# Input-load waits of the first LayerNorm split into shares, and the lead of the row-max pieces in the rotary attention pipeline retimed

A Trainium2 kernel in raw Bass, reviewed for correctness before it was run.

## The reference

~~~python
import numpy as np
import jax
import jax.numpy as jnp
def _softmax(x, axis=-1):
    return jax.nn.softmax(x, axis=axis)
def _gelu(x):
    return jax.nn.gelu(x, approximate=True)
def _silu(x):
    return jax.nn.silu(x)
def _sigmoid(x):
    return jax.nn.sigmoid(x)
def _layernorm(x, axis=-1, eps=1e-05):
    m = jnp.mean(x, axis=axis, keepdims=True)
    v = jnp.var(x, axis=axis, keepdims=True)
    return (x - m) / jnp.sqrt(v + eps)
def _scatter_add(tgt, idx, src, axis=0):
    return tgt.at[idx].add(src)
def _segment_sum(src, seg, n):
    return jax.ops.segment_sum(src, seg, n)
kernel_name = 'mk_hybrid_d1_jaxref_r8_0824bc'
def setup_inputs(seed: int=0):
    np.random.seed(seed)
    _w = jnp.asarray
    def _L0_attn_a_setup():
        import jax, jax.numpy as jnp
        import numpy as np
        NEG_INF = -1e+30
        def rotary_pos_emb(x):
            B, T, H, D = x.shape
            exponents = (jnp.arange(0, D, 2)[:D // 2] // D).astype(jnp.float32)
            freqs = 1.0 / jnp.power(jnp.float32(1000.0), exponents)
            theta = jnp.arange(T, dtype=jnp.float32)[:, None] * freqs[None, :]
            cos = jnp.cos(theta)[None, :, None, :]
            sin = jnp.sin(theta)[None, :, None, :]
            xr = x.astype(jnp.float32).reshape(B, T, H, D // 2, 2)
            x0, x1 = (xr[..., 0], xr[..., 1])
            out = jnp.stack([x0 * cos - x1 * sin, x0 * sin + x1 * cos], axis=-1)
            return out.reshape(B, T, H, D).astype(x.dtype)
        def attention_fwd(x, wq, wk, wv, wo, n_heads=32):
            B, T, C = x.shape
            hd = C // n_heads
            xq = (x @ wq.T).reshape(B, T, n_heads, hd)
            xk = (x @ wk.T).reshape(B, T, n_heads, hd)
            xv = (x @ wv.T).reshape(B, T, n_heads, hd)
            xq = rotary_pos_emb(xq)
            xk = rotary_pos_emb(xk)
            scale = hd ** (-0.5)
            scores = jnp.einsum('bqhd,bkhd->bhqk', xq, xk) * scale
            causal = jnp.tril(jnp.ones((T, T), dtype=bool))
            scores = jnp.where(causal[None, None], scores, NEG_INF)
            probs = jax.nn.softmax(scores.astype(jnp.float32), axis=-1).astype(xq.dtype)
            out = jnp.einsum('bhqk,bkhd->bqhd', probs, xv).reshape(B, T, C)
            return out @ wo.T
        key = jax.random.key(seed)
        ks = jax.random.split(key, 5)
        B, T, C = (2, 256, 512)
        s = 0.02
        return {'x': jax.random.normal(ks[0], (B, T, C), jnp.float32), 'wq': jax.random.normal(ks[1], (C, C), jnp.float32) * s, 'wk': jax.random.normal(ks[2], (C, C), jnp.float32) * s, 'wv': jax.random.normal(ks[3], (C, C), jnp.float32) * s, 'wo': jax.random.normal(ks[4], (C, C), jnp.float32) * s}
    _L0_attn_a_in = _L0_attn_a_setup()
    def _L0_attn_b_setup():
        import jax, jax.numpy as jnp
        import numpy as np
        import math
        B, S, DM = (1, 256, 512)
        H, HKV, HD = (32, 8, 128)
        EPS = 1e-06
        NEG_INF = -1e+30
        def _alibi_slopes(n_heads: int) -> np.ndarray:
            start = 2 ** (-2 ** (-(math.log2(n_heads) - 3)))
            return np.array([start * start ** i for i in range(n_heads)], dtype=np.float32)
        def _rmsnorm(t, w):
            tf = t.astype(jnp.float32)
            inv = jax.lax.rsqrt(jnp.mean(tf * tf, axis=-1, keepdims=True) + EPS)
            return (tf * inv * w).astype(t.dtype)
        key = jax.random.key(seed)
        ks = jax.random.split(key, 5)
        std = 0.02
        return {'x': jax.random.normal(ks[0], (B, S, DM), dtype=jnp.float32), 'Wq': jax.random.normal(ks[1], (H * HD, DM), dtype=jnp.float32) * std, 'Wk': jax.random.normal(ks[2], (HKV * HD, DM), dtype=jnp.float32) * std, 'Wv': jax.random.normal(ks[3], (HKV * HD, DM), dtype=jnp.float32) * std, 'Wo': jax.random.normal(ks[4], (H * HD, DM), dtype=jnp.float32).T * (std / math.sqrt(2 * 32)), 'q_norm_w': jnp.ones((HD,), dtype=jnp.float32), 'k_norm_w': jnp.ones((HD,), dtype=jnp.float32)}
    _L0_attn_b_in = _L0_attn_b_setup()
    def _L0_ffn_setup():
        import jax, jax.numpy as jnp
        import numpy as np
        B, S, D, O, E, R = (2, 512, 512, 512, 8, 16)
        TOP_K = 2
        SCALING = 32.0 / 16.0
        key = jax.random.key(seed)
        k = jax.random.split(key, 6)
        x = jax.random.normal(k[0], (B, S, D), dtype=jnp.float32)
        W_base = jax.random.normal(k[1], (O, D), dtype=jnp.float32) * 0.02
        b_base = jax.random.normal(k[2], (O,), dtype=jnp.float32) * 0.02
        W_router = jax.random.normal(k[3], (E, D), dtype=jnp.float32) * 0.01
        lora_A = jax.random.normal(k[4], (E, R, D), dtype=jnp.float32) * (1.0 / np.sqrt(D))
        lora_B = jax.random.normal(k[5], (E, O, R), dtype=jnp.float32) * 0.02
        return {'x': x, 'W_base': W_base, 'b_base': b_base, 'W_router': W_router, 'lora_A': lora_A, 'lora_B': lora_B}
    _L0_ffn_in = _L0_ffn_setup()
    _d = {'L0_attn_a_x': _L0_attn_a_in['x'], 'L0_attn_a_wq': _L0_attn_a_in['wq'], 'L0_attn_a_wk': _L0_attn_a_in['wk'], 'L0_attn_a_wv': _L0_attn_a_in['wv'], 'L0_attn_a_wo': _L0_attn_a_in['wo'], 'L0_attn_b_Wq': _L0_attn_b_in['Wq'], 'L0_attn_b_Wk': _L0_attn_b_in['Wk'], 'L0_attn_b_Wv': _L0_attn_b_in['Wv'], 'L0_attn_b_Wo': _L0_attn_b_in['Wo'], 'L0_attn_b_q_norm_w': _L0_attn_b_in['q_norm_w'], 'L0_attn_b_k_norm_w': _L0_attn_b_in['k_norm_w'], 'L0_ffn_W_base': _L0_ffn_in['W_base'], 'L0_ffn_b_base': _L0_ffn_in['b_base'], 'L0_ffn_W_router': _L0_ffn_in['W_router'], 'L0_ffn_lora_A': _L0_ffn_in['lora_A'], 'L0_ffn_lora_B': _L0_ffn_in['lora_B']}
    _x0 = _d['L0_attn_a_x']
    _d['L0_attn_a_x'] = jax.random.normal(jax.random.fold_in(jax.random.key(seed), 1), (1, 1024, 512), dtype=_x0.dtype)
    del _x0
    return _d
def reference(L0_attn_a_x, L0_attn_a_wq, L0_attn_a_wk, L0_attn_a_wv, L0_attn_a_wo, L0_attn_b_Wq, L0_attn_b_Wk, L0_attn_b_Wv, L0_attn_b_Wo, L0_attn_b_q_norm_w, L0_attn_b_k_norm_w, L0_ffn_W_base, L0_ffn_b_base, L0_ffn_W_router, L0_ffn_lora_A, L0_ffn_lora_B):
    def _L0_attn_a_ref(x, wq, wk, wv, wo):
        import jax, jax.numpy as jnp
        import numpy as np
        NEG_INF = -1e+30
        def rotary_pos_emb(x):
            B, T, H, D = x.shape
            exponents = (jnp.arange(0, D, 2)[:D // 2] // D).astype(jnp.float32)
            freqs = 1.0 / jnp.power(jnp.float32(1000.0), exponents)
            theta = jnp.arange(T, dtype=jnp.float32)[:, None] * freqs[None, :]
            cos = jnp.cos(theta)[None, :, None, :]
            sin = jnp.sin(theta)[None, :, None, :]
            xr = x.astype(jnp.float32).reshape(B, T, H, D // 2, 2)
            x0, x1 = (xr[..., 0], xr[..., 1])
            out = jnp.stack([x0 * cos - x1 * sin, x0 * sin + x1 * cos], axis=-1)
            return out.reshape(B, T, H, D).astype(x.dtype)
        def attention_fwd(x, wq, wk, wv, wo, n_heads=32):
            B, T, C = x.shape
            hd = C // n_heads
            xq = (x @ wq.T).reshape(B, T, n_heads, hd)
            xk = (x @ wk.T).reshape(B, T, n_heads, hd)
            xv = (x @ wv.T).reshape(B, T, n_heads, hd)
            xq = rotary_pos_emb(xq)
            xk = rotary_pos_emb(xk)
            scale = hd ** (-0.5)
            scores = jnp.einsum('bqhd,bkhd->bhqk', xq, xk) * scale
            causal = jnp.tril(jnp.ones((T, T), dtype=bool))
            scores = jnp.where(causal[None, None], scores, NEG_INF)
            probs = jax.nn.softmax(scores.astype(jnp.float32), axis=-1).astype(xq.dtype)
            out = jnp.einsum('bhqk,bkhd->bqhd', probs, xv).reshape(B, T, C)
            return out @ wo.T
        return attention_fwd(x, wq, wk, wv, wo)
    def _L0_attn_b_ref(x, Wq, Wk, Wv, Wo, q_norm_w, k_norm_w):
        import jax, jax.numpy as jnp
        import numpy as np
        import math
        B, S, DM = (1, 256, 512)
        H, HKV, HD = (32, 8, 128)
        EPS = 1e-06
        NEG_INF = -1e+30
        def _alibi_slopes(n_heads: int) -> np.ndarray:
            start = 2 ** (-2 ** (-(math.log2(n_heads) - 3)))
            return np.array([start * start ** i for i in range(n_heads)], dtype=np.float32)
        def _rmsnorm(t, w):
            tf = t.astype(jnp.float32)
            inv = jax.lax.rsqrt(jnp.mean(tf * tf, axis=-1, keepdims=True) + EPS)
            return (tf * inv * w).astype(t.dtype)
        b, s, _ = x.shape
        G = H // HKV
        q = (x @ Wq.T).reshape(b, s, H, HD).transpose(0, 2, 1, 3)
        k = (x @ Wk.T).reshape(b, s, HKV, HD).transpose(0, 2, 1, 3)
        v = (x @ Wv.T).reshape(b, s, HKV, HD).transpose(0, 2, 1, 3)
        q = _rmsnorm(q, q_norm_w)
        k = _rmsnorm(k, k_norm_w)
        qg = q.reshape(b, HKV, G, s, HD)
        scores = jnp.einsum('bkgqd,bksd->bkgqs', qg, k) / math.sqrt(HD)
        slopes = jnp.asarray(_alibi_slopes(H)).reshape(HKV, G)
        pos = jnp.arange(s, dtype=jnp.float32)
        rel = pos[None, :] - pos[:, None]
        bias = jnp.where(rel > 0, NEG_INF, slopes[:, :, None, None] * rel)
        attn = jax.nn.softmax(scores + bias[None], axis=-1)
        out = jnp.einsum('bkgqs,bksd->bkgqd', attn, v)
        out = out.reshape(b, H, s, HD).transpose(0, 2, 1, 3).reshape(b, s, H * HD)
        return out @ Wo.T
    def _L0_ffn_ref(x, W_base, b_base, W_router, lora_A, lora_B):
        import jax, jax.numpy as jnp
        import numpy as np
        B, S, D, O, E, R = (2, 512, 512, 512, 8, 16)
        TOP_K = 2
        SCALING = 32.0 / 16.0
        d = x.shape[-1]
        n_experts = W_router.shape[0]
        xf = x.reshape(-1, d)
        logits = xf @ W_router.T
        probs = jax.nn.softmax(logits, axis=-1)
        topk_p, topk_i = jax.lax.top_k(probs, TOP_K)
        topk_p = topk_p / jnp.sum(topk_p, axis=-1, keepdims=True)
        w = jnp.sum(jax.nn.one_hot(topk_i, n_experts, dtype=xf.dtype) * topk_p[..., None], axis=1)
        h = jnp.einsum('td,erd->ter', xf, lora_A)
        lora_out = jnp.einsum('ter,eor,te->to', h, lora_B, w) * SCALING
        base = x @ W_base.T + b_base
        return base + lora_out.reshape(x.shape[:-1] + (W_base.shape[0],))
    x = L0_attn_a_x
    x = x + _L0_attn_a_ref(_layernorm(x, axis=-1), L0_attn_a_wq, L0_attn_a_wk, L0_attn_a_wv, L0_attn_a_wo)
    x = x + _L0_ffn_ref(_layernorm(x, axis=-1), L0_ffn_W_base, L0_ffn_b_base, L0_ffn_W_router, L0_ffn_lora_A, L0_ffn_lora_B)
    x = x + _L0_attn_b_ref(_layernorm(x, axis=-1), L0_attn_b_Wq, L0_attn_b_Wk, L0_attn_b_Wv, L0_attn_b_Wo, L0_attn_b_q_norm_w, L0_attn_b_k_norm_w)
    x = x + _L0_ffn_ref(_layernorm(x, axis=-1), L0_ffn_W_base, L0_ffn_b_base, L0_ffn_W_router, L0_ffn_lora_A, L0_ffn_lora_B)
    return x
_drawn_inputs = setup_inputs
def setup_inputs(seed=0):
    import zlib
    import numpy as np
    out = dict(_drawn_inputs(seed))
    spreads = {'L0_attn_b_q_norm_w': (1.0, 0.6), 'L0_attn_b_k_norm_w': (1.0, 0.6)}
    factors = {'L0_attn_a_wq': 7.298,
     'L0_attn_a_wk': 6.664,
     'L0_attn_a_wv': 2.704,
     'L0_attn_a_wo': 2.744,
     'L0_attn_b_Wq': 3.403,
     'L0_attn_b_Wk': 3.346}
    for name, (base, spread) in spreads.items():
        noise = np.random.default_rng([zlib.crc32(name.encode()), seed]).standard_normal(out[name].shape)
        drawn = base * np.exp(spread * noise) if base else spread * noise
        out[name] = jnp.asarray(drawn.astype(out[name].dtype))
    for name, factor in factors.items():
        out[name] = (out[name] * factor).astype(out[name].dtype)
    return out
~~~

## The kernel before

This version passed the check below.

Parts that the change does not touch are left out, as marked.

~~~python
from contextlib import ExitStack
import numpy as np
import concourse.bass as bass
from concourse import mybir
F32 = mybir.dt.float32
F32R = mybir.dt.float32r
BF16 = mybir.dt.bfloat16
U32 = mybir.dt.uint32
ALU = mybir.AluOpType
ACT = mybir.ActivationFunctionType
AX = mybir.AxisListType
P = 128
T = 1024
C = 512
NT = T // P
KC = C // P
W = 512
LN_EPS = 1e-5
HA, DA = 32, 16
GA = 4
NGA = HA // GA
HB, KVB, DB = 32, 8, 128
GB = HB // KVB
RMS_EPS = 1e-6
NE, NR = 8, 16
ER = NE * NR
SCALING = 32.0 / 16.0
NEG = -1e30
SLIDE = T - P
# ... lines 30 to 33 left out
    return [(0, min(w, W))] + ([(W, w)] if w > W else [])
def groups_before_b(u):
    return sum(len(key_groups(v % NT)) for v in range(u))
def three_pass(pe, out, lhs, rhs, start, stop):
    (lh, ll), (rh, rl) = lhs, rhs
    pe.matmul(out, lh, rh, start=start, stop=False)
    pe.matmul(out, lh, rl, start=False, stop=False)
    return pe.matmul(out, ll, rh, start=False, stop=stop)
def start_at_one(sp, semaphores):
    for s in semaphores.values():
        sp.sem_inc(s, 1)
ROTARY_CREDITED = ("piece_scored", "piece_max", "link", "max_turned", "max_out", "scored", "exped", "mixed",
                   "rows_out", "rows_turned", "recip_done", "heads_out", "v4_ready")
ALIBI_CREDITED = ("split", "split_high", "split_o", "projected", "squared", "ms_ready", "rms_ready", "v_high",
                  "scaled", "qk_turned", "qk_high", "qk_low", "bias_ready", "scored", "shifted", "exped",
                  "recip_done", "turned", "pt_high", "pt_low", "mixed", "o_out",
                  "o_high", "o_low", "out_done", "added")
def take_stats(dve, stats, x, i):
    tile, done = stats
    dve.bn_stats(tile[:, i, :], x[:, i, :]).then_inc(done, 1)
class LayerNorm:
    def __init__(self, nc, ctx, own, tag, x, xt_h, xt_l, weights, const, ps, banks=(4, 5, 6), apart=False,
                 stats=None):
        def sb(name, shape, dt=F32):
            return own.enter_context(nc.sbuf_tensor(f"{tag}_{name}", shape, dt))
        def sem(name):
            return ctx.enter_context(nc.semaphore(f"{tag}_{name}"))
        self.x, self.xt_h, self.xt_l, self.weights, self.const = x, xt_h, xt_l, weights, const
        self.apart = apart
        self.stats_given = stats is not None
        self.bank = [ps[:, b, :] for b in banks]
        self.stats, self.stats_done = stats or (sb("stats", [P, NT, 6]), sem("stats_done"))
        self.mean_var = sb("mean_var", [P, NT, 2])
        self.var_eps = sb("var_eps", [P, NT])
        self.rstd = sb("rstd", [P, NT])
        self.xn = sb("xn", [P, len(banks), C])
        self.raw = [sb(f"raw{k}", [P, src.shape[-1]]) for k, (src, _, _) in enumerate(weights)]
        self.raw_in = [sem(f"raw_in{k}") for k in range(len(weights) if apart else 1)]
        self.w_high = sem("w_high")
        self.w_low = sem("w_low")
        self.var_ready = sem("var_ready")
        self.rstd_ready = sem("rstd_ready")
        self.xn_ready = sem("xn_ready")
        self.transposed = sem("transposed")
        self.high_done = sem("high_done")
        self.low_done = sem("low_done")
    def load_weights(self, sp):
        for k, (src, _, _) in enumerate(self.weights):
            sp.dma_start(self.raw[k][:, :], src).then_inc(self.raw_in[k if self.apart else 0], 16)
    def on_vector(self, dve):
        x, xn, mean_var, rstd = self.x, self.xn, self.mean_var, self.rstd
        if not self.stats_given:
            for i in range(NT):
                take_stats(dve, (self.stats, self.stats_done), x, i)
        for i in range(NT):
            dve.wait_ge(self.stats_done, i + 1)
            dve.bn_aggr(mean_var[:, i, :], self.stats[:, i, :]).then_inc(self.stats_done, 1)
        dve.wait_ge(self.stats_done, 2 * NT)
        dve.tensor_scalar(self.var_eps[:, :], mean_var[:, :, 1], LN_EPS, None, ALU.add).then_inc(self.var_ready, 1)
        dve.wait_ge(self.rstd_ready, 1)
        nb = len(self.bank)
        for i in range(NT + 2):
            if i < NT:
                if i >= nb:
                    dve.wait_ge(self.transposed, i - nb + 1)
                dve.tensor_scalar(xn[:, i % nb, :], x[:, i, :], mean_var[:, i, 0:1], rstd[:, i:i + 1],
                                  ALU.subtract, ALU.mult).then_inc(self.xn_ready, 1)
            if i >= 2:
                j = i - 2
                dve.wait_ge(self.high_done, j + 1)
                dve.tensor_tensor(self.xt_l[:, :, j * P:(j + 1) * P],
                                  self.bank[j % nb].rearrange("p (k t) -> p k t", k=KC),
                                  self.xt_h[:, :, j * P:(j + 1) * P].bitcast(F32), ALU.subtract).then_inc(self.low_done, 1)
    def on_pool(self, pool):
        for k, (_, high, low) in enumerate(self.weights):
            if k == 0:
                pool.wait_ge(self.var_ready, 1)
                pool.tensor_tensor(self.rstd[:, :], self.var_eps[:, :], self.const["neg_half"][:, 0:NT],
                                   ALU.pow).then_inc(self.rstd_ready, 1)
            pool.wait_ge(self.w_high, k + 1)
            pool.tensor_tensor(low, self.raw[k][:, :], high.bitcast(F32), ALU.subtract).then_inc(self.w_low, 1)
    def turn(self, pe, i):
        pe.wait_ge(self.xn_ready, i + 1)
        nb = len(self.bank)
        if i >= nb:
            pe.wait_ge(self.low_done, i - nb + 1)
        for k in range(KC):
            last = pe.transpose(self.bank[i % nb][:, k * P:(k + 1) * P], self.xn[:, i % nb, k * P:(k + 1) * P],
                                self.const["ident"][:, :])
        last.then_inc(self.transposed, 1)
    def split_weights(self, act, first=0, end=None):
        for k in list(range(len(self.weights)))[first:end]:
            high = self.weights[k][1]
            if self.apart:
                act.wait_ge(self.raw_in[k], 16)
            elif k == 0:
                act.wait_ge(self.raw_in[0], 16 * len(self.weights))
            act.copy(high, self.raw[k][:, :]).then_inc(self.w_high, 1)
    def take(self, act, i):
        act.wait_ge(self.transposed, i + 1)
        act.copy(self.xt_h[:, :, i * P:(i + 1) * P],
                 self.bank[i % len(self.bank)].rearrange("p (k t) -> p k t", k=KC)).then_inc(self.high_done, 1)
def layer_norm_block(nc, ctx, tag, x, xt_h, xt_l, weights, credited, const, ps, **options):
    with ExitStack() as own:
        norm = LayerNorm(nc, ctx, own, tag, x, xt_h, xt_l, weights, const, ps, **options)
        block = own.enter_context(nc.Block())
        @block.sync
# ... lines 141 to 144 left out
        def _(dve):
            norm.on_vector(dve)
        @block.gpsimd
        def _(pool):
# ... lines 149 to 158 left out
def rotary_projection_block(nc, ctx, norm, xt_h, xt_l, w_h, w_l, v_all, credited, const, ps, parts_dram, x_in):
    def sem(name):
        return ctx.enter_context(nc.semaphore(f"pa_{name}"))
    with ExitStack() as own:
        def sb(name, shape, dt=F32):
            return own.enter_context(nc.sbuf_tensor(f"pa_{name}", shape, dt))
# ... lines 165 to 181 left out
        def take_part(eng, copy, done, i, a):
            n = 3 * i + a
            eng.wait_ge(transposed, n + 1)
            if i % 2 == 0 and i >= 4:
                eng.wait_ge(stored[i // 2 % 2], 16 * 6 * (i // 4))
            copy(stage[:, i // 2 % 2, a, :, (i % 2) * P:(i % 2 + 1) * P],
# ... lines 188 to 224 left out
                pe.wait_ge(low_done, i + 1)
                for a in range(3):
                    n = 3 * i + a
                    if a == 2:
                        pe.wait_ge(staged_dve, i + 1)
                    elif i >= 1:
                        pe.wait_ge(staged_act, 2 * i - 1 + a)
                    for m in range(2 * KC):
                        last = pe.transpose(ps[:, 6 + n % 2, m * 64:(m + 1) * 64].bitcast(BF16),
                                            part[:, i % 2, a, m * P:(m + 1) * P], const["ident_bf"][:, :])
                    last.then_inc(transposed, 1)
            norm.turn(pe, 0)
            for i in range(NT + 1):
                if i < NT:
                    project(i)
                if i >= 1:
                    turn(i - 1)
        @block.scalar
        def _(act):
            norm.split_weights(act, 0, 2)
            for i in range(NT):
                norm.take(act, i)
                if i < 2:
                    norm.split_weights(act, 2 + i, 3 + i)
            for i in range(NT):
                act.wait_ge(projected, i + 1)
                if i >= 2:
                    act.wait_ge(rot_done, i - 1)
                for n in range(2):
                    odd = ps[:, 3 * (i % 2) + n, :].rearrange("p (m two) -> p m two", two=2)[:, :, 1]
                    for f in range(2):
                        last = act.activation(prod[:, i % 2, 2 * n + f, :], odd, ACT.Copy,
                                              scale=const["trig"][:, i, 2 * (1 - n) + 1 - f:2 * (1 - n) + 2 - f])
                last.then_inc(prod_done, 1)
                act.copy(v_all[:, i, :], ps[:, 3 * (i % 2) + 2, :]).then_inc(v_done, 1)
                act.wait_ge(rot_done, i + 1)
                if i >= 2:
                    act.wait_ge(transposed, 3 * (i - 1))
                act.copy(part[:, i % 2, 0, :], rot[:, i % 2, :]).then_inc(high_done, 1)
                if i >= 1:
                    take_part(act, act.copy, staged_act, i - 1, 1)
                act.wait_ge(rest1_done, i + 1)
                act.copy(part[:, i % 2, 1, :], rot[:, i % 2, :]).then_inc(mid_done, 1)
                if i >= 1:
                    take_part(act, act.copy, staged_act, i - 1, 2)
            take_part(act, act.copy, staged_act, NT - 1, 1)
            take_part(act, act.copy, staged_act, NT - 1, 2)
        @block.vector
        def _(dve):
            dve.wait_ge(x_in, 16 * NT)
            norm.on_vector(dve)
            for i in range(NT):
                if i >= 1:
                    take_part(dve, dve.tensor_copy, staged_dve, i - 1, 0)
                dve.wait_ge(prod_done, i + 1)
                if i >= 2:
                    dve.wait_ge(low_done, i - 1)
                for n in range(2):
                    even = ps[:, 3 * (i % 2) + n, :].rearrange("p (m two) -> p m two", two=2)[:, :, 0]
                    out = rot[:, i % 2, n * C:(n + 1) * C].rearrange("p (m two) -> p m two", two=2)
                    cos = const["trig"][:, i, 2 * (1 - n):2 * (1 - n) + 1]
                    sin = const["trig"][:, i, 2 * (1 - n) + 1:2 * (1 - n) + 2]
                    dve.scalar_tensor_tensor(out[:, :, 0], even, cos, prod[:, i % 2, 2 * n, :], ALU.mult, ALU.subtract)
                    last = dve.scalar_tensor_tensor(out[:, :, 1], even, sin, prod[:, i % 2, 2 * n + 1, :],
                                                    ALU.mult, ALU.add)
                last.then_inc(rot_done, 1)
                dve.wait_ge(high_done, i + 1)
                dve.tensor_tensor(rot[:, i % 2, :], rot[:, i % 2, :], part[:, i % 2, 0, :],
                                  ALU.subtract).then_inc(rest1_done, 1)
                dve.wait_ge(mid_done, i + 1)
                dve.tensor_tensor(part[:, i % 2, 2, :], rot[:, i % 2, :], part[:, i % 2, 1, :],
                                  ALU.subtract).then_inc(low_done, 1)
            take_part(dve, dve.tensor_copy, staged_dve, NT - 1, 0)
A_SETS = [("edge", 0, 0), ("rest", 0, 2), ("full", 1, 0), ("full", 1, 2), ("edge", 1, 4), ("rest", 1, 6)]
A_STEPS = [(k, h) for k, (kind, _, _) in enumerate(A_SETS) for h in (range(0, GA, 2) if kind == "rest" else range(GA))]
A_SET_END = [max(t for t, (k, _) in enumerate(A_STEPS) if k == n) for n in range(len(A_SETS))]
A_BODY = 4
A_PARTS = 3
A_ROWS = 6 * DA
def blocks_a(k):
    kind, _, j = A_SETS[k]
    return {"edge": [(j, 0, 0), (j + 1, P, W + P), (j + 3, 3 * P, W)],
            "rest": [(j, 2 * P, 0)],
            "full": [(j, 0, 0), (j + 1, 0, W)]}[kind]
def rotary_attention_block(nc, ctx, v_all, o_all, wo_h, wo_l, credited, const, ps, parts_dram, wo_dram):
    def sem(name):
        return credited[name] if name in credited else ctx.enter_context(nc.semaphore(f"ra_{name}"))
    S = len(A_STEPS)
    SETS = len(A_SETS)
    UNITS = GA * NT
    PIECES = [(hh, i, c, span) for hh in range(GA) for i in range(NT) for c, span in enumerate(key_spans(i))]
    NP = len(PIECES)
    LAST_PIECE = 15
    SPLIT_AT, MAX_AT = 15, 16
    ROWS = A_ROWS + A_PARTS
    LINKS = 5
    FIRST_BANKS = (0, 1, 2, 3, 4, 5)
    PIECE_BANKS = (4, 5, 7)
    SHIFT = 4
    with ExitStack() as own:
        def sb(name, shape, dt=F32):
            return own.enter_context(nc.sbuf_tensor(f"ra_{name}", shape, dt))
        q_st = [sb(f"q_st{b}", [P, GA, T], BF16) for b in range(A_BODY)]
        k_st = [sb(f"k_st{b}", [P, GA, T], BF16) for b in range(A_BODY)]
        v4 = [sb(f"v4{b}", [P, NT, GA, 32]) for b in range(2)]
        pt = sb("pt", [P, 3, GA, 2 * W])
        mask = sb("mask", [P, P], BF16)
        part_max = sb("part_max", [P, 2, UNITS])
        row_max = sb("row_max", [P, UNITS])
        max_rest = sb("max_rest", [P, UNITS])
        max_part = sb("max_part", [P, A_PARTS, UNITS], BF16)
        max_rows = sb("max_rows", [P, P], BF16)
        o_rows = sb("o_rows", [P, 2, W])
        recip = sb("recip", [P, 4, GA])
        gate_pool = sb("gate_pool", [P, 2])
        wo_raw = sb("wo_raw", [P, 2, C])
        wo_in = [sem(f"wo_in{k}") for k in range(KC)]
        wo_high = sem("wo_high")
        wo_low = sem("wo_low")
        copied = sem("copied")
        half_loaded = sem("half_loaded")
        loaded = [sem(f"loaded{b}") for b in range(A_BODY)]
        max_in = [sem(f"max_in{b}") for b in range(A_BODY)]
        made = sem("made")
        piece_scored = sem("piece_scored")
        piece_max = sem("piece_max")
        link = sem("link")
        max_turned = sem("max_turned")
        max_out = sem("max_out")
        scored = sem("scored")
        exped = sem("exped")
        mixed = sem("mixed")
        rows_out = sem("rows_out")
        rows_turned = sem("rows_turned")
        recip_done = sem("recip_done")
        heads_out = sem("heads_out")
        v4_zeroed = sem("v4_zeroed")
        ones_made = sem("ones_made")
        v4_ready = sem("v4_ready")
        block = own.enter_context(nc.Block())
        def count(each, it, g, n):
            return 1 + A_BODY * each * it + each * g + n
        def pieces_before(t):
            total = sum(k1 - k0 + W // 4 for _, _, _, (k0, k1) in PIECES)
            n, width = 0, 0
            while n < NP and width * LAST_PIECE < t * total:
                width += PIECES[n][3][1] - PIECES[n][3][0] + W // 4
                n += 1
# ... lines 373 to 438 left out
        def _(pe):
            def piece(it, g, n, banks=PIECE_BANKS):
                hh, i, c, (k0, k1) = PIECES[n]
                b = g % A_BODY
                first_group = isinstance(it, int) and g == 0
                if n == 0 and first_group:
                    pe.wait_ge(half_loaded, 16 * 12)
                elif n == (NP // 2 if first_group else 0):
                    pe.wait_ge(loaded[b], 16 * 12 * (it + 1 + g // A_BODY))
                pe.wait_ge(piece_max, count(NP, it, g, n + 1 - len(banks)) if n >= len(banks) or g else 1)
                if n == 0:
                    pe.wait_ge(max_out, count(1, it, g, 0))
                out = ps[:, banks[n % len(banks)], 0:k1 - k0]
                last_span = k1 == P * (i + 1)
                last = pe.matmul(out, q_st[b][0:A_ROWS, hh, i * P:(i + 1) * P], k_st[b][0:A_ROWS, hh, k0:k1],
# ... lines 454 to 481 left out
            def mix(it, g, k, n):
# ... lines 483 to 486 left out
                if j == 0:
                    pe.wait_ge(heads_out, count(2, it, g, half))
                if k == 0 and n == 0:
                    pe.wait_ge(v4_ready, count(1, it, g, 1))
                for hh in range(GA):
                    last = pe.matmul(ps[32 * hh:32 * hh + 32, 6, q0:W], v4[g % 2][:, j, hh, :],
                                     pt[:, k % 3, hh, col:col + W - q0], start=j == 0, stop=kind == "rest")
                if n == len(blocks_a(k)) - 1:
                    last.then_inc(mixed, 1)
            def turn_rows(it, g, half):
# ... lines 497 to 506 left out
            turn_max(0, 0)
            for n in range(pieces_before(SHIFT)):
                piece(0, 1, n, PIECE_BANKS)
            pe.wait_ge(ones_made, A_BODY)
            with pe.Fori(0, NGA // A_BODY) as it:
                for tau in range(A_BODY * S + 3):
# ... lines 513 to 515 left out
                    for gg in range(A_BODY):
                        for k in range(SETS):
                            n = tau - (S * gg + A_SET_END[k] + 2)
                            if 0 <= n < len(blocks_a(k)):
                                mix(it, gg, k, n)
                    if g < A_BODY:
                        g, t = (tau + SHIFT) // S, (tau + SHIFT) % S
                        for n in range(pieces_before(t), pieces_before(t + 1)):
                            piece(it, g + 1, n)
                        if t == MAX_AT:
                            turn_max(it, g + 1)
                    for gg, half in jobs_at(tau, 1):
# ... lines 528 to 546 left out
        def _(dve):
            def max_of_piece(it, g, n, banks=PIECE_BANKS):
                hh, i, c, (k0, k1) = PIECES[n]
                u = hh * NT + i
                dve.wait_ge(piece_scored, count(NP, it, g, n + 1))
                dve.tensor_reduce(part_max[:, c, u:u + 1], ps[:, banks[n % len(banks)], 0:k1 - k0], AX.X, ALU.max).then_inc(piece_max, 1)
            def split_max(it, g):
                dve.wait_ge(piece_max, count(NP, it, g, NP))
# ... lines 555 to 576 left out
            take_max(0, 0)
            for n in range(pieces_before(SHIFT)):
                max_of_piece(0, 1, n, PIECE_BANKS)
            with dve.Fori(0, NGA // A_BODY) as it:
                for tau in range(A_BODY * S + 3):
                    g, t = tau // S, tau % S
                    if g < A_BODY:
                        g, t = (tau + SHIFT) // S, (tau + SHIFT) % S
                        for n in range(pieces_before(t), pieces_before(t + 1)):
                            max_of_piece(it, g + 1, n)
                        if t == SPLIT_AT:
                            split_max(it, g + 1)
                        if t == MAX_AT:
                            take_max(it, g + 1)
                    for gg, half in jobs_at(tau, 1):
# ... lines 592 to 599 left out
def rotary_output_block(nc, ctx, x, o_all, w_h, w_l, stats, const, ps):
    def sem(name):
        return ctx.enter_context(nc.semaphore(f"ro_{name}"))
    with ExitStack() as own:
        def sb(name, shape, dt=F32):
            return own.enter_context(nc.sbuf_tensor(f"ro_{name}", shape, dt))
# ... lines 606 to 655 left out
def ffn_block(nc, ctx, tag, norm, x, xt_h, xt_l, w_h, w_l, wb_h, wb_l, const, ps, bias_dram, stats=None, out_dram=None):
    def sem(name):
        return ctx.enter_context(nc.semaphore(f"{tag}_{name}"))
    N = C + ER + NE
    NA = ER + NE
    NH = 256
    with ExitStack() as own:
        def sb(name, shape, dt=F32):
            return own.enter_context(nc.sbuf_tensor(f"{tag}_{name}", shape, dt))
# ... lines 665 to 763 left out
        def _(dve):
            done = [0]
            def link(ins):
                done[0] += 1
                ins.then_inc(step, 1)
                dve.wait_ge(step, done[0])
            norm.on_vector(dve)
            for i in range(NT):
                dve.wait_ge(hid_out, i + 1)
# ... lines 773 to 791 left out
            for i in range(NT + 1):
# ... lines 793 to 797 left out
                if i >= 1:
# ... lines 799 to 801 left out
                    dve.tensor_tensor(x[:, j, :], ps[:, j % 4, :], x[:, j, :], ALU.add).then_inc(added, 1)
                    if stats and j >= 1:
                        dve.wait_ge(added, j)
                        take_stats(dve, stats, x, j - 1)
# ... lines 806 to 808 left out
def alibi_attention_block(nc, ctx, x, xt_h, xt_l, w_h, w_l, credited, const, ps, wqkv_dram, wo_dram):
    def sem(name):
        return credited[name] if name in credited else ctx.enter_context(nc.semaphore(f"ab_{name}"))
    U = GB * NT
    NG = groups_before_b(U)
    JOBS = U // 2
    PAIR = 2 * P
    WEIGHT_JOBS = 12
    NQ = GB * DB
    NW = NQ + 2 * DB
    with ExitStack() as own:
        def sb(name, shape, dt=F32):
            return own.enter_context(nc.sbuf_tensor(f"ab_{name}", shape, dt))
# ... lines 822 to 876 left out
        OUTS = [(2 * pair + t, h) for pair in range(NT // 2 - 1) for h in range(GB) for t in range(2)]
        EARLY = len(OUTS)
        OUTS += [(i, h) for i in (NT - 2, NT - 1) for h in range(GB)]
        NO = len(OUTS)
# ... lines 881 to 884 left out
        def finished(s):
            return (s - 5) // 2 if s >= 5 and s % 2 == 1 else None
        @block.sync
        def _(sp):
# ... lines 889 to 910 left out
        def _(pool):
# ... lines 912 to 917 left out
            def split_step(g, last):
# ... lines 919 to 933 left out
                for n in range(JOBS):
                    for m in range(16 * n // WEIGHT_JOBS, 16 * (n + 1) // WEIGHT_JOBS):
                        if m < 8 or (m < 16 and not last):
                            half_piece(m)
                    pair = slice(n % 4 * PAIR, (n % 4 + 1) * PAIR)
# ... lines 939 to 950 left out
        def _(pe):
            pe.wait_ge(zeroed, 2)
            def project(g, i, first):
                if i == 0:
                    pe.wait_ge(split, 1 + KC * g)
                if i < 2 and not first:
                    pe.wait_ge(added, 1 + NO * g - (NO - EARLY) - 2 + 2 * i)
                if i >= 2:
# ... lines 959 to 1014 left out
            def project_out(g, n):
                i, h = OUTS[n]
                if n == 0:
                    pe.wait_ge(split_o, 1 + GB * g + GB)
                if h == 0 and i % 2 == 0:
                    pe.wait_ge(o_low, 1 + JOBS * g + JOBS - 3 + i // 2)
                if n in (0, 2):
# ... lines 1022 to 1029 left out
            def projections(g, first):
                for i in range(NT + 1):
                    if i < NT:
                        project(g, i, first)
                    if i >= 1:
                        if i >= NT - 1 and not first:
                            for n in outs_of(i - 1):
                                project_out(g - 1, n)
# ... lines 1038 to 1107 left out
        def _(dve):
# ... lines 1109 to 1134 left out
            def projections(g, first):
                for i in range(NT):
                    dve.wait_ge(squared, 1 + NT * g + i + 1)
                    dve.tensor_scalar(ms_eps[:, i, :], sq_sum[:, i, :], 1.0 / DB, RMS_EPS, ALU.mult, ALU.add).then_inc(ms_ready, 1)
                    if 1 <= i < NT - 1:
                        take_qk_low(g, i - 1)
                    if i == NT - 1 and not first:
                        for n in outs_of(NT - 2):
                            add_out(g - 1, n)
# ... lines 1144 to 1168 left out
                        dve.wait_ge(scored, 1 + U * g + s + 1)
                        dve.wait_ge(turned, 1 + NG * g + (groups_before_b(s - 2) if s >= 3 else 0))
                        dve.memset(gate[:, s:s + 1], 0.0)
                        dve.tensor_tensor_reduce(out=prob[:, s % 3, 0:w],
                                                 in0=ps[:, 2 * (s % 2):2 * (s % 2) + 2, :].rearrange("p a b -> p (a b)")[:, 0:w],
                                                 in1=bias[:, SLIDE - i * P:T], scale=-1.0, scalar=3e38,
                                                 op0=ALU.add, op1=ALU.min,
                                                 accum_out=neg_max[:, s:s + 1]).then_inc(shifted, 1)
                    if 0 <= s - 2 < U:
                        v = s - 2
                        job, col = v // 2, (v % 2) * P
                        for k, (j0, nb) in enumerate(key_groups(v % NT)):
                            n = groups_before_b(v) + k
                            s0 = place(job % 4, j0)
                            dve.wait_ge(pt_high, 1 + NG * g + n + 1)
                            dve.tensor_tensor(pt_l[:, job % 2, s0:s0 + nb, col:col + P],
                                              ps[:, 4 + n % 3, 0:nb * P].rearrange("p (j q) -> p j q", q=P),
                                              pt_h[:, job % 2, s0:s0 + nb, col:col + P].bitcast(F32),
                                              ALU.subtract).then_inc(pt_low, 1)
                    if s >= U:
                        for n in range(4 * (s - U), 4 * (s - U + 1)):
                            add_out(g, n)
            projections(0, True)
            with dve.Fori(0, KVB - 1) as g:
                attention(g)
                for n in range(16, EARLY):
                    add_out(g, n)
                projections(g + 1, False)
            attention(KVB - 1)
            for n in range(16, NO):
                add_out(KVB - 1, n)
def hybrid_layer_kernel(nc, ins, out_dram):
    with ExitStack() as ctx:
        def sb(name, shape, dt=F32):
            return ctx.enter_context(nc.sbuf_tensor(name, shape, dt))
        x = sb("x", [P, NT, C])
        const = {
            "ident": sb("ident", [P, P]),
            "ident_bf": sb("ident_bf", [P, P], BF16),
            "rel": sb("rel", [P, T]),
            "trig": sb("trig", [P, NT, 4]),
            "slopes": sb("slopes", [P, HB]),
            "iota": sb("iota", [P, NE]),
            "neg_half": sb("neg_half", [P, NT]),
            "w_norm": sb("w_norm", [P, DB]),
        }
        w_norm2 = sb("w_norm2", [P, 2, DB])
        ps = ctx.enter_context(nc.psum_tensor("ps", [P, 8, W], F32))
        parts_dram = [nc.dram_tensor(f"parts{a}", [2 * (C + 2 * GA * DA), T], BF16, kind="Internal").ap() for a in range(3)]
        x_in = ctx.enter_context(nc.semaphore("x_in"))
        loaded = ctx.enter_context(nc.semaphore("const_loaded"))
        made = ctx.enter_context(nc.semaphore("const_made"))
        def with_xt(tag, w_drams, use, merged=True, **options):
            with ExitStack() as own:
                xt_h = own.enter_context(nc.sbuf_tensor(f"{tag}_xt_h", [P, KC, T], F32R))
                xt_l = own.enter_context(nc.sbuf_tensor(f"{tag}_xt_l", [P, KC, T], F32R))
                parts, pieces = [], []
                for m, dram in enumerate(w_drams):
                    rows, n = dram.shape
                    high, low = (own.enter_context(nc.sbuf_tensor(f"{tag}_w{m}_{part}", [P, rows // P, n], F32R))
                                 for part in "hl")
                    parts += [high, low]
                    pieces += [(dram[k * P:(k + 1) * P, :], high[:, k, :], low[:, k, :]) for k in range(rows // P)]
                if merged:
                    norm = LayerNorm(nc, ctx, own, f"{tag}n", x, xt_h, xt_l, pieces, const, ps, **options)
                    use(norm, xt_h, xt_l, *parts)
                else:
                    layer_norm_block(nc, ctx, f"{tag}n", x, xt_h, xt_l, pieces, b_credited, const, ps, **options)
                    use(xt_h, xt_l, *parts)
        def stats_of(tag):
            return sb(f"{tag}_stats", [P, NT, 6]), ctx.enter_context(nc.semaphore(f"{tag}_stats_done"))
        f1_stats, b_stats = stats_of("f1"), stats_of("b")
        a_credited = {n: ctx.enter_context(nc.semaphore(f"ra_{n}")) for n in ROTARY_CREDITED}
        b_credited = {n: ctx.enter_context(nc.semaphore(f"ab_{n}")) for n in ALIBI_CREDITED}
        def ffn(tag, stats=None, next_stats=None, out=None):
            with_xt(tag, [ins["wf"], ins["wb"]], lambda norm, h, l, w_h, w_l, wb_h, wb_l: ffn_block(
                nc, ctx, tag, norm, x, h, l, w_h, w_l, wb_h, wb_l, const, ps, ins["bf"], next_stats, out), stats=stats)
        with ExitStack() as rotary:
            v_all = rotary.enter_context(nc.sbuf_tensor("v_all", [P, NT, C], F32))
            def start(first_norm, h, l, w_h, w_l):
                with nc.Block() as block:
                    @block.sync
                    def _(sp):
                        for name in ("ident", "rel", "trig", "slopes", "iota"):
                            sp.dma_start(const[name][:], ins[name]).then_inc(loaded, 16)
                        sp.dma_start(w_norm2[:, :, :], ins["w_norm"].partition_broadcast(P)).then_inc(loaded, 16)
                        for i in range(NT):
                            sp.dma_start(x[:, i, :], ins["x"][i * P:(i + 1) * P, :]).then_inc(x_in, 16)
                        first_norm.load_weights(sp)
                        sp.wait_ge(loaded, 16 * 6)
                    @block.vector
                    def _(dve):
                        dve.memset(const["neg_half"][:, :], -0.5)
                        dve.wait_ge(loaded, 16 * 6)
                        dve.tensor_copy(const["ident_bf"][:, :], const["ident"][:, :])
                        dve.scalar_tensor_tensor(const["w_norm"][:, :], w_norm2[:, 0, :], DB ** -0.5, w_norm2[:, 1, :],
                                                 ALU.mult, ALU.mult).then_inc(made, 1)
                        dve.wait_ge(made, 1)
                rotary_projection_block(nc, ctx, first_norm, h, l, w_h, w_l, v_all, a_credited, const, ps,
                                        parts_dram, x_in)
            with_xt("a", [ins["wa"]], start, banks=(6, 7, 5), apart=True)
            o_all = rotary.enter_context(nc.sbuf_tensor("o_all", [P, NT, C], F32))
            wo_h = rotary.enter_context(nc.sbuf_tensor("wao_h", [P, KC, C], F32R))
            wo_l = rotary.enter_context(nc.sbuf_tensor("wao_l", [P, KC, C], F32R))
            rotary_attention_block(nc, ctx, v_all, o_all, wo_h, wo_l, a_credited, const, ps, parts_dram, ins["wao"])
            rotary_output_block(nc, ctx, x, o_all, wo_h, wo_l, f1_stats, const, ps)
        ffn("f1", f1_stats, b_stats)
        with_xt("b", [ins["wqkv"][0]], lambda h, l, w_h, w_l: alibi_attention_block(
            nc, ctx, x, h, l, w_h, w_l, b_credited, const, ps, ins["wqkv"], ins["wbo"]), merged=False, stats=b_stats)
        ffn("f2", out=out_dram)
def tables():
    p = np.arange(P, dtype=np.float32)[:, None]
    rel = np.arange(T, dtype=np.float32)[None, :] - np.float32(SLIDE) - p
    rel = np.where(rel > 0, np.float32(NEG), rel).astype(np.float32)
    theta = (np.arange(NT, dtype=np.float32)[None, :] * P + p)
    cos, sin = np.cos(theta), np.sin(theta)
    scale = np.float32(DA ** -0.5)
    trig = np.stack([cos, sin, cos * scale, sin * scale], axis=-1).astype(np.float32)
    start = 2.0 ** (-2.0 ** (-(np.log2(HB) - 3)))
    slopes = np.array([start * start ** i for i in range(HB)], dtype=np.float32)
    return {
        "ident": np.eye(P, dtype=np.float32),
        "rel": rel,
        "trig": trig,
        "slopes": np.tile(slopes[None, :], (P, 1)),
        "iota": np.tile(np.arange(NE, dtype=np.float32)[None, :], (P, 1)),
    }
def layouts(i):
    wq = np.asarray(i["L0_attn_b_Wq"]).reshape(KVB, GB * DB, C)
    wk = np.asarray(i["L0_attn_b_Wk"]).reshape(KVB, DB, C)
    wv = np.asarray(i["L0_attn_b_Wv"]).reshape(KVB, DB, C)
    qkv = np.concatenate([wq, wk, wv], axis=1).transpose(0, 2, 1)
    a = [np.asarray(i[f"L0_attn_a_{n}"]) for n in ("wq", "wk", "wv")]
    lora_a = np.asarray(i["L0_ffn_lora_A"]).reshape(ER, C)
    return {
        "x": np.asarray(i["L0_attn_a_x"]).reshape(T, C),
        "wa": np.concatenate([w.T for w in a], axis=1),
# ... lines 1306 to 1313 left out
def kernel(**inputs):
# ... lines 1315 to 1318 left out
    ins = {n: nc.dram_tensor(f"in_{n}", a.shape, mybir.dt.from_np(a.dtype), kind="ExternalInput").ap()
           for n, a in arrays.items()}
    out = nc.dram_tensor("out_0_dram", (T, C), F32, kind="ExternalOutput").ap()
    hybrid_layer_kernel(nc, ins, out)
    r = run_bass_kernel_spmd(nc, [{f"in_{n}": a for n, a in arrays.items()}], core_ids=[0])
    return r.results[0]["out_0_dram"].reshape(1, T, C)
~~~

## The change

The first LayerNorm should start its statistics as soon as part of `x` has arrived. The eight row loads therefore count on four semaphores, and the Vector engine waits for each pair just before it reads that pair. In rotary attention, the score pieces that find the next group's row maxima start two steps earlier and spread over 17 steps instead of 15. `SPLIT_AT`, `MAX_AT` and `SHIFT` move together, so the split and transpose of the maxima stay at the same place in the body.

~~~diff
--- before.py
+++ after.py
@@ -79,12 +79,14 @@
         self.low_done = sem("low_done")
     def load_weights(self, sp):
         for k, (src, _, _) in enumerate(self.weights):
             sp.dma_start(self.raw[k][:, :], src).then_inc(self.raw_in[k if self.apart else 0], 16)
-    def on_vector(self, dve):
+    def on_vector(self, dve, x_in=()):
         x, xn, mean_var, rstd = self.x, self.xn, self.mean_var, self.rstd
         if not self.stats_given:
             for i in range(NT):
+                if x_in and i % (NT // len(x_in)) == 0:
+                    dve.wait_ge(x_in[i * len(x_in) // NT], 16 * NT // len(x_in))
                 take_stats(dve, (self.stats, self.stats_done), x, i)
         for i in range(NT):
             dve.wait_ge(self.stats_done, i + 1)
             dve.bn_aggr(mean_var[:, i, :], self.stats[:, i, :]).then_inc(self.stats_done, 1)
@@ -270,10 +272,9 @@
             take_part(act, act.copy, staged_act, NT - 1, 1)
             take_part(act, act.copy, staged_act, NT - 1, 2)
         @block.vector
         def _(dve):
-            dve.wait_ge(x_in, 16 * NT)
-            norm.on_vector(dve)
+            norm.on_vector(dve, x_in)
             for i in range(NT):
                 if i >= 1:
                     take_part(dve, dve.tensor_copy, staged_dve, i - 1, 0)
                 dve.wait_ge(prod_done, i + 1)
@@ -313,15 +314,15 @@
     SETS = len(A_SETS)
     UNITS = GA * NT
     PIECES = [(hh, i, c, span) for hh in range(GA) for i in range(NT) for c, span in enumerate(key_spans(i))]
     NP = len(PIECES)
-    LAST_PIECE = 15
-    SPLIT_AT, MAX_AT = 15, 16
+    LAST_PIECE = 17
+    SPLIT_AT, MAX_AT = 17, 18
     ROWS = A_ROWS + A_PARTS
     LINKS = 5
     FIRST_BANKS = (0, 1, 2, 3, 4, 5)
     PIECE_BANKS = (4, 5, 7)
-    SHIFT = 4
+    SHIFT = 6
     with ExitStack() as own:
         def sb(name, shape, dt=F32):
             return own.enter_context(nc.sbuf_tensor(f"ra_{name}", shape, dt))
         q_st = [sb(f"q_st{b}", [P, GA, T], BF16) for b in range(A_BODY)]
@@ -1214,9 +1215,9 @@
         }
         w_norm2 = sb("w_norm2", [P, 2, DB])
         ps = ctx.enter_context(nc.psum_tensor("ps", [P, 8, W], F32))
         parts_dram = [nc.dram_tensor(f"parts{a}", [2 * (C + 2 * GA * DA), T], BF16, kind="Internal").ap() for a in range(3)]
-        x_in = ctx.enter_context(nc.semaphore("x_in"))
+        x_in = [ctx.enter_context(nc.semaphore(f"x_in{share}")) for share in range(4)]
         loaded = ctx.enter_context(nc.semaphore("const_loaded"))
         made = ctx.enter_context(nc.semaphore("const_made"))
         def with_xt(tag, w_drams, use, merged=True, **options):
             with ExitStack() as own:
@@ -1252,9 +1253,9 @@
                         for name in ("ident", "rel", "trig", "slopes", "iota"):
                             sp.dma_start(const[name][:], ins[name]).then_inc(loaded, 16)
                         sp.dma_start(w_norm2[:, :, :], ins["w_norm"].partition_broadcast(P)).then_inc(loaded, 16)
                         for i in range(NT):
-                            sp.dma_start(x[:, i, :], ins["x"][i * P:(i + 1) * P, :]).then_inc(x_in, 16)
+                            sp.dma_start(x[:, i, :], ins["x"][i * P:(i + 1) * P, :]).then_inc(x_in[i * len(x_in) // NT], 16)
                         first_norm.load_weights(sp)
                         sp.wait_ge(loaded, 16 * 6)
                     @block.vector
                     def _(dve):
~~~

## The check

The check is the build for the chip, then a run in the instruction-level simulator with its race detector on. The run must end, and the outputs must be finite and agree with the reference within bounds. The ways it can end:

A. it passes
B. a data race: two accesses to the same memory (SBUF, PSUM or DRAM) that nothing orders, a PSUM bank conflict among them
C. a semaphore race: a wait that different increments can meet, or an increment or clear that is not ordered with a wait and can change what the wait sees
D. deadlock or hang: instructions wait on each other for ever, whether the build finds the cycle, the simulator stops, or the run times out
E. NaN or inf turns up in an output or on the way
F. wrong values: finite, but they differ from the reference by more than the check allows
G. a read of memory that was never written or still holds another tile's data, or an access out of bounds
H. the build refuses the kernel: no space, an operand or instruction that the hardware rules do not allow, or a check of the builder such as low-precision accumulation
I. the chip stops the program with an error

## The review, before the run

**Input semaphores.** Row tile i increments `x_in[i * len(x_in) // NT]`, which is `x_in[i // 2]`. Each semaphore receives two DMAs, or 32. `on_vector` waits at i = 0, 2, 4, 6 on indices 0, 1, 2, 3 for `16 * NT // len(x_in)` = 32.

Two DMAs share each semaphore, but the wait is for the full total. No early engine completions of one load can stand in for the other, the hazard that the Trainium skill's "DMA: Bandwidth & Descriptors" describes.

The "a" norm is built without `stats`, so the branch with the waits is taken. All four shares are waited before `bn_aggr` and before `xn` is formed from `x`. Loads still in flight write other slices `x[:, i, :]` than the one `bn_stats` reads. Other callers pass no `x_in`, and `if x_in and ...` short-circuits before any division.

Three more semaphores are allocated. Counting the visible ones and estimating the rest gives under 200 of the 256 on the core, of which some are reserved.

**Where the steps fall.** `A_STEPS` has 4+2+4+4+4+2 = 20 entries, so S = 20. The split falls at body step 17−6 = 11 (before, 15−4 = 11) and the max at 18−6 = 12 (before, 16−4 = 12). Only the first pieces move, from step 16 to step 14 of the group two before the one they serve.

`pieces_before(17)` is NP = 48, so all pieces are issued by t = 16, before the split at t = 17. MAX_AT = 18 is below S.

**Prologue against loop.** With 24576 units of width, `pieces_before(6)` is 18 (before, `pieces_before(4)` was 14). PE and Vector both run `range(pieces_before(SHIFT))` first, and the loop resumes at t = SHIFT. At tau = 79, (79+6)%20 = 5, so a trip ends at piece 18 of group 5, and the next trip continues there as group 1. `count(48, 0, 5, n)` equals `count(48, 1, 1, n)`, and `loaded[1]` is asked for two loads at that point.

**PSUM banks 4, 5, 7.** A piece waits for `piece_max` of the piece three earlier. Since 48 % 3 = 0, this holds across groups. Group 0 uses six banks, but piece 0 of group 1 also waits for `max_out`, which follows every group 0 reduction. The same wait protects the bank of the transposed maxima, whichever it is. `mix` stays in bank 6, and its times do not change.

**`part_max` reuse.** Vector rewrites it from step 14. The split that reads it is at 11, and `take_max` at 12 should wait for the PE transpose of the split result. Two steps of distance instead of four do not weaken that chain.

**Deadlock.** The new PE wait at step 14 needs `max_out` from Vector's step 12. Vector's reductions at step 14 need PE's pieces of that step. Both engines list pieces in the same tau order, so every edge points forward.

**Buffers.** `q_st` and `k_st` have four slots. Group g's pieces start long after group g−4 finished scoring, and they read rows `0:A_ROWS`, apart from the max rows. The last trip computes 18 pieces of a group 9 that does not exist. The scratch tensors have 2·640 rows, ten groups of 64 for each of q and k. The earlier version already ran 14 such pieces, so that load and its count existed. The additional four read further columns of the same loaded tiles, and the results are unused.

**Numerics.** The pieces and their maxima are unchanged; only their schedule differs.

**Least trust.** The SP program in the omitted lines deserves the least trust. If the load of group g waited for something produced between steps 14 and 16, the earlier piece would hang. The four-slot design and the existing lead make that unlikely.

Chances: A 88%, B 3%, C 1%, D 4%, E 0.5%, F 1%, G 1%, H 1%, I 0.5%.

Forecast: A

## The result

The version passed the check.

## Which parts matter

Each of these was run through the same check:

- the change without its part at lines 87 to 87 (from `take_stats(dve, (self.stats, self.stats_done), x, i)`) of the kernel before: failed with a data race ("RaceCondition: Single-core race (core 0) / READ(x) without proper synchronization with prior op WRITE(x) that updates x_in0 to 16, but this READ only waited on x_in0 >= 0. The prior op is SDMA packets on HWDGE queue of SP (qSPDynamicHW) engines 0,1,2,3,4,5,6,7,8,9,10,11,12,13,14,15 (#6 on engine 0). / Prior Instruction I-58 :  SP DMACopy out=[dt.float32@x_set:[[4096, 128], [1, 512]]] in=[dt.float32@in_x_set:[[512, 128], [1, 512]]] queue=qSPDynamicHW mode=Copy oob_is_err=True cce_op=AluOpType.bypass single_packet=False ant_dge_precooked=True  update:S[x_i")

## Why

**Input shares.** SP loads row tile i of `x` and counts it on `x_in[i * len(x_in) // NT]`. With `len(x_in)` = 4 and `NT` = 8 that is `x_in[i // 2]`, so each semaphore receives two loads and ends at 32. The Vector engine stops at i = 0, 2, 4, 6 in `dve.wait_ge(x_in[i * len(x_in) // NT], 16 * NT // len(x_in))`. It stops for 32, on indices 0, 1, 2 and 3. Each pair of tiles has therefore landed before `take_stats` reads it.

One run decides that these waits carry the order. Without the two lines before `take_stats`, the check failed with a data race on `READ(x)`, which "only waited on x_in0 >= 0" while the write by SP's DMA "updates x_in0 to 16". Nothing else orders the loads with this first read. The end of the first block does not: SP waits there only for the constants, `sp.wait_ge(loaded, 16 * 6)`.

All four waits come before the `bn_aggr` loop and before `xn` is formed from `x` on the same engine. A wait for 16 instead of 32 could have been met by increments of both loads together, with neither tile of the pair sure to have landed (not run). The Trainium skill's page "DMA: Bandwidth & Descriptors" describes that hazard for two loads in flight on one semaphore. The full total has no such ambiguity.

**The three constants of the pieces.** `LAST_PIECE` = 17 gives `pieces_before(16)` = 46 and `pieces_before(17)` = 48 = `NP`. The last two pieces belong to t = 16, and `split_max` follows at t = 17. It waits with `dve.wait_ge(piece_max, count(NP, it, g, NP))`, a count that the Vector engine's own reductions raise. Had `SPLIT_AT` stayed at 15, that engine would have waited after 46 reductions for two that stand later in its own program: a hang (not run).

**`SHIFT`.** PE and Vector both run `range(pieces_before(SHIFT))` before the loop, which is 18 pieces of group 1. The body then resumes at t = 6. Its last step with `g < A_BODY` is tau = 79, where (79 + 6) % 20 = 5, so a trip ends at piece 18 of group 5. `count(48, it, 5, n)` equals `count(48, it + 1, 1, n)`, so the next trip continues without a gap or a repeat. A shift altered on one engine only would have made the two disagree on the step of the pieces and, at the end of the last trip, on how many there are (not run).

**Banks and `part_max`.** A piece waits for the reduction three pieces earlier, and three banks rotate. 48 is a multiple of 3, so the rotation also holds across groups. The first piece of a group waits for `max_out` of the group before, and the Vector reduction waits for `piece_scored`. The earlier start at body step 14 still follows the split at 11 and the take at 12.

**What is not settled.** No run leaves out the retimed constants, alone or together, so their safety rests on the pass and on this counting. The SP loads of `q_st` and `k_st`, the rest of `split_max` after its first wait and the body of `take_max` are in lines left out. No timing is shown, so nothing says that either change made the kernel faster.

## On a chip

By the Trainium skill's page "DMA: Bandwidth & Descriptors", a semaphore's full increment means that the data has landed, and the code waits for the full 32 of each pair. A run on a chip is not shown. Whether the earlier start saves time there rests on nothing shown.

## The review in hindsight

The forecast was right. The deciding step was counting both sides of the new semaphores: two DMAs each, "or 32", against waits at i = 0, 2, 4, 6 for 32. The run without those waits shows that this was the place to look, since it fails with a race on `x`.

The tau arithmetic also stands: 18 pieces in the prologue, 18 at the end of a trip, the split after piece 48. Its sentence "Only the first pieces move" is too narrow: piece 24, for one, moves from body step 3 to 2. The review says that all pieces are issued by t = 16 but does not say what a smaller `SPLIT_AT` would have done.

The semaphore total of "under 200" was partly an estimate; the build accepted the kernel, but no run shows the number.

## What to carry to other kernels

When one input wait is split into shares, count for each semaphore the DMAs that raise it, and check that the reader waits for that full total before its first read of the share. The run without the waits shows that a block boundary need not order a load still in flight. Where several loads in flight share a semaphore, a smaller sum than their full total does not tell which of them have landed.
